# A change to a kernel

A Trainium2 kernel in Tile. Each change is traced through the code before it is run; then its result is given, and at the end why.

## The inputs

From the reference program:

~~~python
kernel_name = 'mk_gnn_ffn_d4_gnn_r8_32a928'
~~~

The reference program's inputs, by name, type and shape:

~~~text
x: float32 [256, 768]
src: int32 [4096]
dst: int32 [4096]
edge_type_3: int32 [4096]
L0_gnn_query_embs: float32 [8, 64, 768]
L0_gnn_W_rel1: float32 [3, 768, 768]
L0_gnn_W_root1: float32 [768, 768]
L0_gnn_b1: float32 [768]
L0_gnn_W_rel2: float32 [3, 768, 768]
L0_gnn_W_root2: float32 [768, 768]
L0_gnn_b2: float32 [768]
L0_gnn_Wg: float32 [768, 1536]
L0_gnn_bg: float32 [768]
L0_gnn_Wq: float32 [768, 1536]
L0_gnn_bq: float32 [768]
L0_ffn_g1: float32 [768]
L0_ffn_b1: float32 [768]
L0_ffn_g2: float32 [768]
L0_ffn_b2: float32 [768]
L0_ffn_Wr: float32 [768]
L0_ffn_br: float32 []
L0_ffn_Wq: float32 [768, 768]
L0_ffn_bq: float32 [768]
L0_ffn_Wk: float32 [768, 768]
L0_ffn_bk: float32 [768]
L0_ffn_Wv: float32 [768, 768]
L0_ffn_bv: float32 [768]
L0_ffn_Wo: float32 [768, 768]
L0_ffn_bo: float32 [768]
L0_ffn_Wm: float32 [768, 768]
L0_ffn_bm: float32 [768]
L0_ffn_W1: float32 [768, 384]
L0_ffn_bf1: float32 [384]
L0_ffn_W2: float32 [384, 768]
L0_ffn_bf2: float32 [768]
L1_gnn_W1: float32 [768, 1024]
L1_gnn_a_src1: float32 [4, 256]
L1_gnn_a_dst1: float32 [4, 256]
L1_gnn_b1: float32 [1024]
L1_gnn_g1: float32 [1024]
L1_gnn_be1: float32 [1024]
L1_gnn_Wr1: float32 [768, 1024]
L1_gnn_br1: float32 [1024]
L1_gnn_W2: float32 [1024, 768]
L1_gnn_a_src2: float32 [1, 768]
L1_gnn_a_dst2: float32 [1, 768]
L1_gnn_b2: float32 [768]
L1_gnn_g2: float32 [768]
L1_gnn_be2: float32 [768]
L1_gnn_Wr2: float32 [1024, 768]
L1_gnn_br2: float32 [768]
L1_ffn_Wr: float32 [8, 768]
L1_ffn_Wi: float32 [8, 384, 768]
L1_ffn_bi: float32 [8, 384]
L1_ffn_Wo: float32 [8, 768, 384]
L1_ffn_bo: float32 [8, 768]
L2_gnn_W1: float32 [1024, 768]
L2_gnn_att_src1: float32 [8, 128]
L2_gnn_att_dst1: float32 [8, 128]
L2_gnn_b1: float32 [1024]
L2_gnn_W2: float32 [768, 1024]
L2_gnn_att_src2: float32 [1, 768]
L2_gnn_att_dst2: float32 [1, 768]
L2_gnn_b2: float32 [768]
L2_ffn_gate_w: float32 [8, 768]
L2_ffn_gate_b: float32 [8]
L2_ffn_W1: float32 [8, 768, 768]
L2_ffn_B1: float32 [8, 768]
L2_ffn_W3: float32 [8, 768, 768]
L2_ffn_B3: float32 [8, 768]
L2_ffn_W2: float32 [8, 384, 768]
L2_ffn_B2: float32 [8, 768]
L2_ffn_Ws1: float32 [768, 768]
L2_ffn_Bs1: float32 [768]
L2_ffn_Ws3: float32 [768, 768]
L2_ffn_Bs3: float32 [768]
L2_ffn_Ws2: float32 [384, 768]
L2_ffn_Bs2: float32 [768]
L3_gnn_W: float32 [64, 64]
L3_gnn_attn_l: float32 [1, 12, 64]
L3_gnn_attn_r: float32 [1, 12, 64]
L3_gnn_W_res: float32 [64, 64]
L3_ffn_W_qkv: float32 [2304, 768]
L3_ffn_b_qkv: float32 [2304]
L3_ffn_W_gate: float32 [8, 768]
L3_ffn_b_gate: float32 [8]
L3_ffn_A: float32 [8, 16, 768]
L3_ffn_B_lora: float32 [8, 2304, 16]
L3_ffn_W_proj: float32 [768, 768]
L3_ffn_b_proj: float32 [768]
~~~

## The kernel

This version passes the check below. Parts that the changes do not touch are left out, as marked.

~~~python
from contextlib import ExitStack
import concourse.bass as bass
import concourse.tile as tile
from concourse import mybir
from concourse._compat import with_exitstack
from concourse.masks import make_identity
F32 = mybir.dt.float32
BF16 = mybir.dt.bfloat16
F16 = mybir.dt.float16
I32 = mybir.dt.int32
AF = mybir.ActivationFunctionType
OP = mybir.AluOpType
AX = mybir.AxisListType
P = 128
N = 256
NC = 2
D = 768
KD = D // P
NE = 4096
NREL = 3
NB, LQ = 8, 64
NPB = N // NB
EPS = 1e-5
BIG = 1e30
QSCALE = 0.125
COLS = [
# ... lines 27 to 32 left out
COL_AT = {}
NCOL = 0
# ... lines 35 to 37 left out
SMALL = [("L0_ffn_br", 1), ("L2_ffn_gate_b", 8), ("L3_ffn_b_gate", 8)]
SMALL_AT = {}
NSMALL = 0
# ... lines 41 to 44 left out
def graph_ffn_stack_kernel(ctx: ExitStack, tc: tile.TileContext, a: dict, out: bass.AP):
    nc = tc.nc
    const = ctx.enter_context(tc.tile_pool(name="const", bufs=1))
    small = ctx.enter_context(tc.tile_pool(name="small", bufs=3))
    wpool = ctx.enter_context(tc.tile_pool(name="weights", bufs=4))
    pools = {}
    def psum_pools(stack, banks, pairs):
        pools["ps"] = stack.enter_context(tc.tile_pool(name="psum", bufs=banks, space=bass.MemoryType.PSUM))
        pools["acc"] = stack.enter_context(tc.tile_pool(name="psacc", bufs=pairs, space=bass.MemoryType.PSUM))
    def bank(name="ps"):
        return pools["ps"].tile([P, 512], F32, tag="ps", name=name)
    def acc2(name="acc"):
        return pools["acc"].tile([P, 2, 512], F32, tag="acc", name=name)
    first_psum = ExitStack()
    psum_pools(first_psum, 2, 3)
    def st(shape, name, dtype=F32):
        return small.tile(shape, dtype, tag=name, name=name)
    def load_w(src, name):
        K, M = src.shape
        kc = K // P
        view = src.rearrange("(c p) n -> p c n", p=P)
        if kc * M <= KD * D:
            t = wpool.tile([P, kc, M], F32, tag="w", name=name)
            nc.sync.dma_start(t, view)
            return lambda k, lo, hi: t[:, k, lo:hi]
        if kc > KD:
            h = kc // 2
            ts = []
            for i in range(2):
                t = wpool.tile([P, h, M], F32, tag="w", name=f"{name}_{i}")
                nc.sync.dma_start(t, view[:, i * h:(i + 1) * h, :])
                ts.append(t)
            return lambda k, lo, hi: ts[k // h][:, k % h, lo:hi]
        h = M // 2
        ts = []
        for i in range(2):
            t = wpool.tile([P, kc, h], F32, tag="w", name=f"{name}_{i}")
            nc.sync.dma_start(t, view[:, :, i * h:(i + 1) * h])
            ts.append(t)
        return lambda k, lo, hi: ts[lo // h][:, k, lo - (lo // h) * h:hi - (lo // h) * h]
    def mm_t(ps, w, lo, xT, kcs, start=True, stop=True):
        for k in range(kcs):
            nc.tensor.matmul(ps, w(k, lo, lo + P), xT[:, k, :], start=start and k == 0, stop=stop and k == kcs - 1)
    def mm_n(acc, w, xT, kcs, c, m, stop=True):
        h = m // 2
        for i in range(2):
            for k in range(kcs):
                nc.tensor.matmul(acc[:, i, :h], xT[:, k, c * P:(c + 1) * P], w(k, i * h, (i + 1) * h),
                                 start=k == 0, stop=stop and k == kcs - 1)
    def halves(t):
        return t.rearrange("p (a n) -> p a n", a=2)
    x = const.tile([P, NC, D], F32, name="x")
    nc.sync.dma_start(x, a["x"].rearrange("(c p) d -> p c d", p=P))
    ids = const.tile([P, 3, NE // P], I32, name="ids")
    for i, n in enumerate(("src", "dst", "edge_type_3")):
        nc.sync.dma_start(ids[:, i, :], a[n].rearrange("(p c) -> p c", p=P))
    cols = const.tile([P, NCOL], F32, name="cols")
    nc.gpsimd.dma_start(cols, a["cols"])
    smalls = const.tile([P, NSMALL], F32, name="smalls")
    nc.gpsimd.dma_start(smalls, a["smalls"].partition_broadcast(P))
    def col(name, i):
        at = COL_AT[name] + i
        return cols[:, at:at + 1]
    qcols = const.tile([P, 2, KD], F32, name="qcols")
    for i, n in enumerate(("L0_ffn_bq", "L3_ffn_b_qkv")):
        nc.vector.tensor_scalar(qcols[:, i, :], cols[:, COL_AT[n]:COL_AT[n] + KD], QSCALE, None, op0=OP.mult)
    ident = const.tile([P, P], F32, name="ident")
    make_identity(nc, ident)
    ones = const.tile([P, P], F32, name="ones")
    nc.vector.memset(ones, 1.0)
    tri_i = const.tile([P, 8, 8], I32, name="tri_i")
    nc.gpsimd.iota(tri_i, pattern=[[1, 8], [-1, 8]], base=0, channel_multiplier=0)
    tri = const.tile([P, 8, 8], F32, name="tri")
    nc.vector.tensor_scalar(tri, tri_i, 0.0, None, op0=OP.is_gt)
    eps_t = const.tile([P, 1], F32, name="eps_t")
    nc.vector.memset(eps_t, EPS)
    def layernorm(src, dst, d, g=None, b=None):
        nch = 2
        w = d // nch
        stats = st([P, NC, nch, 6], "ln_stats")
        mv = st([P, NC, 2], "ln_mv")
        rs = st([P, NC], "ln_rs")
        for c in range(NC):
            for j in range(nch):
                nc.vector.bn_stats(stats[:, c, j, :], src[:, c, j * w:(j + 1) * w])
            nc.vector.bn_aggr(mv[:, c, :], stats[:, c, :, :])
        nc.scalar.activation(rs, mv[:, :, 1], AF.Sqrt, bias=eps_t)
        nc.vector.reciprocal(rs, rs)
        for c in range(NC):
            nc.vector.tensor_scalar(dst[:, c, :], src[:, c, :], mv[:, c, 0:1], rs[:, c:c + 1],
                                    op0=OP.subtract, op1=OP.mult)
            if g is not None:
                nc.vector.tensor_tensor(dst[:, c, :], dst[:, c, :], g, OP.mult)
                nc.vector.tensor_tensor(dst[:, c, :], dst[:, c, :], b, OP.add)
    def to_t(src, dst, kcs):
        for k in range(0, kcs, 2):
            ps = bank("ps_tr").rearrange("p (k n) -> p k n", k=2)
            for j in range(2):
                for c in range(NC):
                    nc.tensor.transpose(ps[:, j, c * P:(c + 1) * P], src[:, c, (k + j) * P:(k + j + 1) * P], ident)
            nc.scalar.copy(dst[:, k:k + 2, :], ps)
    def row_bcast(dst, col_of, n):
        for i in range(0, n, 2):
            w = min(2, n - i)
            ps = bank("ps_row").rearrange("p (k n) -> p k n", k=2)
            for j in range(w):
                for c in range(NC):
                    nc.tensor.matmul(ps[:, j, c * P:(c + 1) * P], col_of(c, i + j).to_broadcast([P, P]), ident,
                                     start=True, stop=True)
            nc.scalar.copy(dst[:, i:i + w, :], ps[:, :w, :])
# ... lines 155 to 168 left out
    def softmax8(v):
        m = st([P, NC], "sm_m")
        nc.vector.tensor_reduce(m, v, AX.X, OP.max)
        nc.vector.tensor_tensor(v, v, m[:, :, None].to_broadcast([P, NC, 8]), OP.subtract)
        nc.scalar.activation(v, v, AF.Exp)
    def normalize8(v):
        s = st([P, NC], "sm_s")
        nc.vector.tensor_reduce(s, v, AX.X, OP.add)
        nc.vector.reciprocal(s, s)
        nc.vector.tensor_tensor(v, v, s[:, :, None].to_broadcast([P, NC, 8]), OP.mult)
    def router(xT, wr):
        wrt = st([P, KD, 8], "router_w")
        nc.sync.dma_start(wrt, wr.rearrange("(c p) e -> p c e", p=P))
        ps = bank("ps_router")
        for c in range(NC):
            for k in range(KD):
                nc.tensor.matmul(ps[:, c * 8:(c + 1) * 8], xT[:, k, c * P:(c + 1) * P], wrt[:, k, :],
                                 start=k == 0, stop=k == KD - 1)
        lg = st([P, NC, 8], "router_l")
        nc.vector.tensor_copy(lg, ps[:, :16].rearrange("p (c e) -> p c e", c=NC))
        return lg
    def attention(pool, qT, kT, v, ctxT):
        def weigh(hp):
            acc = acc2("lg_acc")
            lg = acc.rearrange("p j (c n) -> p j c n", c=NC)
            for c in range(NC):
                for j in range(2):
                    r = slice(j * 64, (j + 1) * 64)
                    nc.tensor.matmul(lg[:, j, c, :], qT[r, hp, c * P:(c + 1) * P], kT[r, hp, :], start=True, stop=True)
            m = st([P, 2, NC], "at_m")
            nc.vector.tensor_reduce(m, lg, AX.X, OP.max, negate=True)
            pr = pool.tile([P, 2, NC, N], F32, tag="at_p", name="at_p", bufs=3)
            s = st([P, 2, NC], "at_s")
# ... lines 202 to 210 left out
        def mix(hp, pr):
            pt = pool.tile([P, 2, NC, N], F32, tag="at_pt", name="at_pt", bufs=2)
# ... lines 213 to 230 left out
    def gat(pool, xl, H, C, asrc, adst, cnt, neg, clamp, post):
        hc = H * C
        a2 = st([P, 2, NC, H], f"gat_a{H}")
        for w, row in enumerate((asrc, adst)):
            for c in range(NC):
                tmp = pool.tile([P, hc], F32, tag="gat_tmp", name="gat_tmp")
                nc.vector.tensor_tensor(tmp, xl[:, c, :], row, OP.mult)
                nc.vector.tensor_reduce(a2[:, w, c, :], tmp.rearrange("p (h c) -> p h c", h=H), AX.X, OP.add)
        arow = pool.tile([P, H, N], F32, tag="gat_row", name="gat_row", bufs=1)
        row_bcast(arow, lambda c, i: a2[:, 0, c, i:i + 1], H)
        for d in range(NC):
            z = pool.tile([P, H, N], F32, tag="gat_z", name="gat_z", bufs=2)
            e = pool.tile([P, H, N], F32, tag="gat_e", name="gat_e", bufs=1 if H > 8 else 2)
# ... lines 244 to 256 left out
            pt = pool.tile([P, H, NC, P], F32, tag="gat_z", name="gat_pt", bufs=2)
# ... lines 258 to 274 left out
    def scaled(dst, acc, rs, H, C):
        half = H * C // 2
        if H == 1:
            nc.vector.tensor_scalar(halves(dst), acc[:, :, :half], rs, None, op0=OP.mult)
            return
        h2 = H // 2
        for i in range(2):
            nc.vector.tensor_tensor(
                dst[:, i * half:(i + 1) * half].rearrange("p (h c) -> p h c", h=h2),
                acc[:, i, :half].rearrange("p (h c) -> p h c", h=h2),
                rs[:, i * h2:(i + 1) * h2, None].to_broadcast([P, h2, C]), OP.mult)
    rel_ctx = ExitStack()
    relT = rel_ctx.enter_context(tc.tile_pool(name="relp", bufs=1)).tile([P, NC, NREL, N], F32, name="relT")
    cnt = const.tile([P, NC, N], F32, name="cnt")
    pin = tc.keep_in_program_order
    with tc.tile_pool(name="g0", bufs=1) as g0, tc.tile_pool(name="g0t", bufs=3) as g0t, \
            tc.tile_pool(name="g0w", bufs=5) as g0w:
        def wtile(name, shape):
            n = shape[0] * shape[1]
            return g0w.tile([P, 2048], F32, tag="z", name=name)[:, :n].rearrange("p (a b) -> p a b", a=shape[0])
        xn = wtile("xn", (NC, D))
        layernorm(x, xn, D)
        hT = g0t.tile([P, KD, N], F32, tag="t", name="xT")
        to_t(xn, hT, KD)
        def z_of(w, hT, z, c):
            acc = acc2("z_acc")
            mm_n(acc, w, hT, KD, c, D)
            nc.scalar.copy(halves(z[:, c, :]), acc[:, :, :384])
        ws = [load_w(a["L0_gnn_W_rel1"][r], "w_rel") for r in range(NREL)]
        w_root = load_w(a["L0_gnn_W_root1"], "w_root")
        qT = g0.tile([P, KD, NB * LQ], F32, name="qT")
        nc.sync.dma_start(qT, a["L0_gnn_qT"].rearrange("(c p) n -> p c n", p=P))
        bg = g0.tile([P, KD], F32, name="bg")
        nc.sync.dma_start(bg, a["L0_gnn_bg"].rearrange("(c p) -> p c", p=P))
        zs0 = [wtile("z", (NC, D)) for _ in range(NREL)]
        pieces = [(r, c) for r in range(NREL) for c in range(NC)]
        with tc.tile_pool(name="graph", bufs=1) as gp, tc.tile_pool(name="onehot", bufs=5) as oh:
            iota_i = gp.tile([P, NREL * N], I32, name="iota_i")
            nc.gpsimd.iota(iota_i, pattern=[[1, NREL * N]], base=0, channel_multiplier=0)
            idf = gp.tile([P, 3, NE // P], F32, name="idf")
            nc.vector.tensor_copy(idf, ids)
            key = gp.tile([P, NE // P], F32, name="key")
            nc.vector.scalar_tensor_tensor(key, idf[:, 2, :], float(N), idf[:, 1, :], op0=OP.mult, op1=OP.add)
            iota_h = gp.tile([P, NREL * N], F16, name="iota_h")
# ... lines 319 to 321 left out
            for e in range(NE // P):
                src1 = oh.tile([P, N], BF16, name="src1")
                nc.vector.tensor_scalar(src1, iota_h[:, :N], idf[:, 0, e:e + 1], None, op0=OP.is_equal)
                key1 = oh.tile([P, NREL * N], BF16, name="key1")
# ... lines 326 to 330 left out
                if e % 8 == 7:
                    r, c = pieces.pop(0)
                    z_of(ws[r], hT, zs0[r], c)
            for s in range(NC):
                nc.vector.tensor_copy(halves(relT[:, s, :, :].rearrange("p r n -> p (r n)")), accs[s][:, :, :384])
            deg = acc2("deg")
# ... lines 337 to 341 left out
            allT = gp.tile([P, NC, N], F32, name="allT")
            nc.vector.tensor_tensor(allT, relT[:, :, 0, :], relT[:, :, 1, :], OP.add)
            nc.vector.tensor_tensor(allT, allT, relT[:, :, 2, :], OP.add)
            rdeg = gp.tile([P, NREL, N], F32, name="rdeg")
# ... lines 346 to 349 left out
            for r, c in pieces:
                z_of(ws[r], hT, zs0[r], c)
# ... lines 352 to 357 left out
        gt = gate_ctx.enter_context(tc.tile_pool(name="gate", bufs=1))
        ga = gt.tile([P, NB, D], BF16, name="ga")
        gb = gt.tile([P, 2, NB, D], BF16, name="gb")
        sela = gt.tile([P, 8, LQ], BF16, name="sela")
        selb = gt.tile([P, 2, 8, LQ], BF16, name="selb")
# ... lines 363 to 365 left out
        nodes = gt.tile([P, 16], F32, name="nodes")
# ... lines 367 to 371 left out
        def split3(ps, w, name):
            t = g0w.tile([P, 2048], F32, tag="z", name=name)
            rest = t[:, :w]
            parts = t[:, D:D + 3 * w // 2].bitcast(BF16).rearrange("p (s d) -> p s d", s=3)
            if w == D:
                first, r2 = halves(parts[:, 0, :]), halves(rest)
            else:
                first, r2 = parts[:, 0, :], rest
            nc.scalar.copy(first, ps)
            nc.vector.tensor_tensor(r2, ps, first, OP.subtract)
            nc.scalar.copy(parts[:, 1, :], rest)
            nc.vector.tensor_tensor(parts[:, 2, :], rest, parts[:, 1, :], OP.subtract)
            return parts
        def qg_steps(w, halves_of):
            for c, i in halves_of:
                fs = slice(i * 384, (i + 1) * 384)
                ps = bank("ps_qg")[:, :384]
                for k in range(KD):
                    pin(nc.tensor.matmul(ps, qT[:, k, c * P:(c + 1) * P], w(k, i * 384, (i + 1) * 384),
                                         start=k == 0, stop=k == KD - 1))
                    if k == KD - 1:
                        parts = split3(ps, 384, "qg")
                        for j in range(2):
                            b, r = c * 2 + j, slice(j * 64, (j + 1) * 64)
                            nc.sync.dma_start(ga[0:64, b, fs], parts[r, 0, :])
                            nc.sync.dma_start(ga[64:P, b, fs], parts[r, 1, :])
                            for u in range(2):
                                nc.sync.dma_start(gb[0:64, u, b, fs], parts[r, 2, :])
                    yield
        for layer in range(2):
            bias = ("L0_gnn_b1", "L0_gnn_b2")[layer]
            if layer == 0:
                zs, w = zs0, w_root
            else:
                zs = []
                for r in range(NREL):
                    w = load_w(a["L0_gnn_W_rel2"][r], "w_rel")
                    z = wtile("z", (NC, D))
                    for c in range(NC):
                        z_of(w, hT, z, c)
                    zs.append(z)
                w = load_w(a["L0_gnn_W_root2"], "w_root")
            gT = g0t.tile([P, KD, N], F32, tag="t", name="gT")
            for o in range(KD):
                ps = bank("ps_rgcn")[:, :N]
                mm_t(ps, w, o * P, hT, KD, stop=False)
# ... lines 418 to 422 left out
            hT = gT
            later = iter(())
            if layer == 0:
                w_gb = load_w(a["L0_gnn_WgBT"], "w_gb")
                todo = [(c, i) for c in range(NB // 2) for i in range(2)]
                for _ in qg_steps(w_gb, todo[:3]):
                    pass
                later = qg_steps(w_gb, todo[3:])
            w = load_w(a["L0_gnn_WgAT"], "w_ga")
            for c in range(NC):
                acc = acc2("hg_acc")
                mm_n(acc, w, hT, KD, c, D)
                parts = split3(acc[:, :, :384], D, "hg")
                for j in range(4):
                    for u in range(2):
                        for i in range(3):
                            n0 = j * NPB + u * 16
                            nc.sync.dma_start(gb[64 + i * 16:80 + i * 16, u, c * 4 + j, :], parts[n0:n0 + 16, i, :])
            qiT = g0t.tile([P, KD, N], F32, tag="t", name="qiT")
            q_ps = {}
            def form(b, f):
                fs = slice(f * P, (f + 1) * P)
                g = wtile("gate", (NPB, LQ))
                for u in range(2):
                    acc = acc2("gate_acc")
                    for i in range(2):
                        pin(nc.tensor.matmul(acc[:, i, :], ga[:, b, fs], sela, start=True, stop=False))
                        pin(nc.tensor.matmul(acc[:, i, :], gb[0:112, u, b, fs], selb[0:112, i], start=False, stop=True))
                    next(later, None)
                    pin(nc.scalar.activation(g[:, u * 16:(u + 1) * 16, :].rearrange("p n l -> p (n l)"),
                                             acc.rearrange("p a n -> p (a n)"), AF.Sigmoid, bias=bg[:, f:f + 1]))
                return g
            def total(b, f, g):
                pin(nc.vector.tensor_reduce(qiT[:, f, b * NPB:(b + 1) * NPB], g, AX.X, OP.add))
            units = [(b, f) for b in range(NB) for f in range(KD)]
            waiting = []
            for n, (b, f) in enumerate(units):
                if f == 0:
                    q_ps[b] = bank("ps_q")[:, :KD * LQ].rearrange("p (k l) -> p k l", k=KD)
                    nc.scalar.copy(q_ps[b], qT[:, :, b * LQ:(b + 1) * LQ])
                g = form(b, f)
                if n % 3 != 2:
                    q = qT[:, f, None, b * LQ:(b + 1) * LQ].to_broadcast([P, NPB, LQ])
                    pin(nc.gpsimd.tensor_tensor(g, g, q, OP.mult))
                    waiting.append((b, f, g))
                    continue
                late, waiting = waiting, []
                if n > 2:
                    total(*before)
                total(*late[0])
                pin(nc.vector.tensor_tensor(g, g, q_ps[b][:, f, None, :].to_broadcast([P, NPB, LQ]), OP.mult))
# ... lines 474 to 476 left out
            wa = load_w(a["L0_gnn_WqAT"], "w_qa")
            wb = load_w(a["L0_gnn_WqBT"], "w_qb")
            nT = g0t.tile([P, KD, N], F32, tag="t", name="nT")
            for o in range(KD):
                ps = bank("ps_alpha")[:, :N]
                mm_t(ps, wa, o * P, hT, KD, stop=False)
                mm_t(ps, wb, o * P, qiT, KD, start=False)
                two = wtile("two", (2, N))
                al, th = two[:, 0, :], two[:, 1, :]
                nc.scalar.activation(al, ps, AF.Sigmoid, bias=col("L0_gnn_bq", o))
                nc.scalar.activation(th, qiT[:, o, :], AF.Tanh)
                nc.vector.tensor_tensor(th, th, hT[:, o, :], OP.subtract)
                nc.vector.tensor_tensor(th, th, al, OP.mult)
                nc.vector.tensor_tensor(nT[:, o, :], th, hT[:, o, :], OP.add)
            hT = nT
        gate_ctx.close()
        for c in range(NC):
            acc = acc2("h_acc")
            for k in range(KD):
                nc.tensor.transpose(acc[:, k // 3, (k % 3) * P:(k % 3 + 1) * P], hT[:, k, c * P:(c + 1) * P], ident)
            nc.vector.tensor_tensor(halves(x[:, c, :]), acc[:, :, :384], halves(x[:, c, :]), OP.add)
    first_psum.close()
    psum_pools(ctx, 4, 2)
    rel_ctx.close()
    rows = ctx.enter_context(tc.tile_pool(name="rows", bufs=6))
    masks = ctx.enter_context(tc.tile_pool(name="masks", bufs=1))
    neg = masks.tile([P, NC, N], F32, name="neg")
    cnt1 = masks.tile([P, NC, N], F32, name="cnt1")
    neg1 = masks.tile([P, NC, N], F32, name="neg1")
    def row(name):
        src = a[name]
        t = rows.tile([P, 1024], F32, tag="row", name="row")[:, :src.shape[0]]
        nc.gpsimd.dma_start(t, src.partition_broadcast(P))
        return t
    with tc.tile_pool(name="f0", bufs=4) as f0, tc.tile_pool(name="f0t", bufs=5) as f0t, \
            tc.tile_pool(name="f0a", bufs=3) as f0a:
        def nat(name):
            return f0.tile([P, NC, D], F32, tag="nat", name=name)
        def tr(name):
            return f0t.tile([P, KD, N], F32, tag="t", name=name)
# ... lines 517 to 520 left out
        nT = tr("nT")
        to_t(nrm, nT, KD)
        before = f0a.tile([P, NC, N], F32, name="before", bufs=1)
        for c in range(NC):
            bi = f0a.tile([P, N], I32, name="before_i", bufs=2)
            nc.gpsimd.iota(bi, pattern=[[1, N]], base=-c * P, channel_multiplier=-1)
            nc.vector.tensor_scalar(before[:, c, :], bi, 0.0, None, op0=OP.is_lt)
        ps = bank("ps_score")[:, :N]
        for k in range(KD):
            nc.tensor.matmul(ps, col("L0_ffn_Wr", k).to_broadcast([P, P]), nT[:, k, :], start=k == 0, stop=k == KD - 1)
        sc = f0a.tile([P, N], F32, name="sc", bufs=1)
        at = SMALL_AT["L0_ffn_br"]
        nc.scalar.activation(sc, ps, AF.Sigmoid, bias=smalls[:, at:at + 1])
        own = f0a.tile([P, NC], F32, name="own", bufs=1)
        mask = f0a.tile([P, NC], F32, name="mask", bufs=1)
        keep = f0a.tile([P, NC], F32, name="keep", bufs=1)
        wcol = f0a.tile([P, NC], F32, name="wcol", bufs=1)
        for c in range(NC):
            t1 = f0a.tile([P, N], F32, name="t1", bufs=2)
            t2 = f0a.tile([P, N], F32, name="t2", bufs=2)
# ... lines 541 to 554 left out
        ps = bank("ps_pool")
# ... lines 556 to 559 left out
        pooled = f0a.tile([P, KD], F32, name="pooled", bufs=1)
# ... lines 561 to 623 left out
    with tc.tile_pool(name="g1", bufs=1) as g1, tc.tile_pool(name="g1a", bufs=2) as g1a:
        hc = 1024
        xn = g1.tile([P, NC, D], F32, name="xn1")
        layernorm(x, xn, D)
        h0T = g1.tile([P, KD, N], F32, name="h0T")
        to_t(xn, h0T, KD)
        w = load_w(a["L1_gnn_W1"], "w_g1")
        xl = g1.tile([P, NC, hc], F32, name="xl1")
# ... lines 632 to 635 left out
        h1 = g1.tile([P, NC, hc], F32, name="h1")
        asrc, adst, b1 = row("L1_gnn_a_src1"), row("L1_gnn_a_dst1"), row("L1_gnn_b1")
        def post(d, acc, rs):
            scaled(h1[:, d, :], acc, rs, 4, 256)
            nc.vector.tensor_tensor(h1[:, d, :], h1[:, d, :], b1, OP.add)
# ... lines 641 to 649 left out
        h1T = g1.tile([P, 8, N], F32, name="h1T")
        to_t(h1, h1T, 8)
        w = load_w(a["L1_gnn_W2"], "w_g2")
        xl2 = g1.tile([P, NC, D], F32, name="xl2")
# ... lines 654 to 657 left out
        h2 = g1.tile([P, NC, D], F32, name="h2")
        asrc, adst, b2 = row("L1_gnn_a_src2"), row("L1_gnn_a_dst2"), row("L1_gnn_b2")
        def post(d, acc, rs):
            scaled(h2[:, d, :], acc, rs, 1, D)
            nc.vector.tensor_tensor(h2[:, d, :], h2[:, d, :], b2, OP.add)
# ... lines 663 to 672 left out
    def add_acc(accs):
        for c in range(NC):
            nc.vector.tensor_tensor(halves(x[:, c, :]), accs[c][:, :, :384], halves(x[:, c, :]), OP.add)
    def weights_t(pool, cw, n, name):
        cwT = pool.tile([n, N], F32, name=name)
        nc.vector.memset(cwT, 1.0)
        ps = bank("ps_cw")
        for c in range(NC):
            nc.tensor.transpose(ps[:8, c * P:(c + 1) * P], cw[:, c, :], ident)
        nc.vector.tensor_copy(cwT[:8, :], ps[:8, :N])
        return cwT
    def down(accs, gT, w, first):
        for c in range(NC):
            for i in range(2):
                for k in range(3):
                    nc.tensor.matmul(accs[c][:, i, :384], gT[:, k, c * P:(c + 1) * P],
                                     w(k, i * 384, (i + 1) * 384), start=first and k == 0, stop=False)
    def down_bias(accs, cwT, b):
        for c in range(NC):
            for i in range(2):
                nc.tensor.matmul(accs[c][:, i, :384], cwT[:, c * P:(c + 1) * P], b[:, i * 384:(i + 1) * 384],
                                 start=False, stop=True)
    with tc.tile_pool(name="f1", bufs=1) as f1, tc.tile_pool(name="f1a", bufs=3) as f1a:
        xn = f1.tile([P, NC, D], F32, name="xn2")
        layernorm(x, xn, D)
        xT = f1.tile([P, KD, N], F32, name="xT2")
        to_t(xn, xT, KD)
        bo = f1.tile([8, D], F32, name="bo1")
# ... lines 701 to 706 left out
        wrow = f1.tile([P, 8, N], F32, name="wrow1")
# ... lines 708 to 710 left out
        for e in range(8):
            wi = load_w(a["L1_ffn_WiT"][e], "w_i")
            wo = load_w(a["L1_ffn_WoT"][e], "w_o")
            gT = f1a.tile([P, 3, N], F32, name="gT1")
# ... lines 715 to 722 left out
    with tc.tile_pool(name="g2", bufs=1) as g2, tc.tile_pool(name="g2a", bufs=2) as g2a:
        hc = 1024
        xn = g2.tile([P, NC, D], F32, tag="n", name="xn3")
        layernorm(x, xn, D)
        xT = g2.tile([P, 8, N], F32, tag="t", name="xT3")[:, :KD, :]
        to_t(xn, xT, KD)
        w = load_w(a["L2_gnn_W1T"], "w_g3")
        xl = g2.tile([P, NC, hc], F32, tag="l", name="xl3")
# ... lines 731 to 734 left out
        h1 = g2.tile([P, NC, hc], F32, name="h3")
        asrc, adst, b1 = row("L2_gnn_att_src1"), row("L2_gnn_att_dst1"), row("L2_gnn_b1")
        def post(d, acc, rs):
            scaled(h1[:, d, :], acc, rs, 8, 128)
            nc.vector.tensor_tensor(h1[:, d, :], h1[:, d, :], b1, OP.add)
            nc.vector.tensor_scalar(h1[:, d, :], h1[:, d, :], 0.0, None, op0=OP.max)
        gat(g2a, xl, 8, 128, asrc, adst, cnt, neg, OP.add, post)
        h1T = g2.tile([P, 8, N], F32, tag="t", name="h3T")
        to_t(h1, h1T, 8)
        w = load_w(a["L2_gnn_W2T"], "w_g4")
        xl2 = g2.tile([P, NC, D], F32, tag="n", name="xl4")
# ... lines 746 to 749 left out
        h2 = g2.tile([P, NC, hc], F32, tag="l", name="h4")[:, :, :D]
        asrc, adst, b2 = row("L2_gnn_att_src2"), row("L2_gnn_att_dst2"), row("L2_gnn_b2")
        def post(d, acc, rs):
            scaled(h2[:, d, :], acc, rs, 1, D)
            nc.vector.tensor_tensor(h2[:, d, :], h2[:, d, :], b2, OP.add)
            nc.vector.tensor_tensor(x[:, d, :], x[:, d, :], h2[:, d, :], OP.add)
        gat(g2a, xl2, 1, D, asrc, adst, cnt, neg, OP.add, post)
    with tc.tile_pool(name="f2", bufs=1) as f2, tc.tile_pool(name="f2a", bufs=3) as f2a:
        xn = f2.tile([P, NC, D], F32, name="xn4")
        layernorm(x, xn, D)
        xT = f2.tile([P, KD, N], F32, name="xT4")
        to_t(xn, xT, KD)
        b2 = f2.tile([9, D], F32, name="b2")
# ... lines 763 to 767 left out
        at = SMALL_AT["L2_ffn_gate_b"]
        s8 = st([P, NC, 8], "s8")
        nc.vector.tensor_tensor(s8, cw, smalls[:, None, at:at + 8].to_broadcast([P, NC, 8]), OP.add)
        sg = st([P, NC, 4], "sg")
# ... lines 772 to 780 left out
        wrow = f2.tile([P, 8, N], F32, name="wrow2")
# ... lines 782 to 784 left out
        for e in range(9):
# ... lines 786 to 792 left out
            gT = f2a.tile([P, 3, N], F32, name="gT2")
            for o in range(3):
# ... lines 795 to 798 left out
                h = f2a.tile([P, 2, N], F32, name="hsw")
# ... lines 800 to 806 left out
                sgm = f2a.tile([P, N], F32, name="sgm")
# ... lines 808 to 815 left out
    with tc.tile_pool(name="g3", bufs=1) as g3, tc.tile_pool(name="g3a", bufs=2) as g3a:
        xn = g3.tile([P, NC, D], F32, tag="n", name="xn5")
        layernorm(x, xn, D)
        xT = g3.tile([P, KD, N], F32, name="xT5")
        to_t(xn, xT, KD)
        bd = g3.tile([P, 2, P], F32, name="bd")
# ... lines 822 to 825 left out
        ft = g3.tile([P, NC, D], F32, name="ft")
        res = g3.tile([P, NC, D], F32, name="res")
# ... lines 828 to 834 left out
        h = g3.tile([P, NC, D], F32, tag="n", name="h5")
        def post(d, acc, rs):
            scaled(h[:, d, :], acc, rs, 12, 64)
            nc.vector.tensor_tensor(h[:, d, :], h[:, d, :], res[:, d, :], OP.add)
            nc.vector.scalar_tensor_tensor(x[:, d, :], h[:, d, :], 0.0, x[:, d, :], op0=OP.max, op1=OP.add)
        gat(g3a, ft, 12, 64, row("L3_gnn_attn_l"), row("L3_gnn_attn_r"), cnt, neg, OP.max, post)
    with tc.tile_pool(name="f3", bufs=1) as f3, tc.tile_pool(name="f3a", bufs=3) as f3a:
        xn = f3.tile([P, NC, D], F32, name="xn6")
        layernorm(x, xn, D)
        xT = f3.tile([P, KD, N], F32, name="xT6")
        to_t(xn, xT, KD)
        wa = load_w(a["L3_ffn_AT"], "w_a")
        bl = f3.tile([P, 3 * D], F32, name="bl")
        nc.sync.dma_start(bl, a["L3_ffn_BT"])
        cw = router(xT, a["L3_ffn_W_gateT"])
        at = SMALL_AT["L3_ffn_b_gate"]
# ... lines 851 to 856 left out
        ad = f3.tile([P, NC, P], F32, name="ad")
        ps = bank("ps_ad").rearrange("p (c n) -> p c n", c=4)
# ... lines 859 to 865 left out
        adT = f3.tile([P, N], F32, name="adT")
        ps = bank("ps_adT")[:, :N]
# ... lines 868 to 870 left out
        aT = f3.tile([P, KD, N], F32, name="aT6")
        kT = f3.tile([P, KD, N], F32, name="kT6")
# ... lines 873 to 883 left out
        v = f3.tile([P, NC, D], F32, name="v6")
# ... lines 885 to 895 left out
        cT = f3.tile([P, KD, N], F32, name="cT6")
# ... lines 897 to 908 left out
    def split(w, axis):
        return np.concatenate([np.take(w, range(0, w.shape[axis], 2), axis), np.take(w, range(1, w.shape[axis], 2), axis)], axis)
# ... lines 911 to 949 left out
def kernel(**inputs):
# ... lines 951 to 954 left out
    for name, v in _laid_out(inputs).items():
        arrays[f"in_{name}"] = v
        args[name] = nc.dram_tensor(f"in_{name}", v.shape, mybir.dt.from_np(v.dtype), kind="ExternalInput").ap()
    out = nc.dram_tensor("out_0", (N, D), F32, kind="ExternalOutput").ap()
# ... lines 959 to 963 left out
~~~

## The check

Each version is built for the chip and then run in the instruction-level simulator with its race detector on. The run must end, and the outputs must be finite and agree with the reference within bounds. A version can fail by a data race, a semaphore race, a deadlock, NaN or inf, wrong values, a read of memory that it has not written, or a refusal by the build. The simulator fills memory that was never written with NaN and refuses most reads of bytes that still belong to an earlier tile. Tile gives a tile its slot at its first write; tiles of one tag take their slots in the order in which the code first writes them, while other ready work may be reordered; a deadlock over slots is found when the kernel is built. The race detector takes semaphore waits and drains, with what follows from them, as order. Queue order serves between TensorE's matmuls and transposes, except in the row-tile case below; on another engine it does not order a compute instruction's write after an earlier compute instruction's read, whatever the distance. It also counts as data races, when nothing orders them, two engines on one PSUM bank and 32-partition quadrant, reads included; two matmuls from different row tiles of one tiling mode into one bank and quadrant; and two Pool instructions in which different Q7 cores both read or both write the same 16 partitions, the cores being counted from each operand's start partition. A wait on an engine's compute instruction covers its earlier compute instructions. Most reads of SBUF or PSUM bytes last written under another tensor's name are refused, padding included.

## Change 1, to the kernel above

~~~diff
--- before.py
+++ after.py
@@ -45,20 +45,20 @@
 def graph_ffn_stack_kernel(ctx: ExitStack, tc: tile.TileContext, a: dict, out: bass.AP):
     nc = tc.nc
     const = ctx.enter_context(tc.tile_pool(name="const", bufs=1))
-    small = ctx.enter_context(tc.tile_pool(name="small", bufs=3))
+    small = ctx.enter_context(tc.tile_pool(name="small", bufs=2))
     wpool = ctx.enter_context(tc.tile_pool(name="weights", bufs=4))
-    pools = {}
-    def psum_pools(stack, banks, pairs):
-        pools["ps"] = stack.enter_context(tc.tile_pool(name="psum", bufs=banks, space=bass.MemoryType.PSUM))
-        pools["acc"] = stack.enter_context(tc.tile_pool(name="psacc", bufs=pairs, space=bass.MemoryType.PSUM))
+    psum = ctx.enter_context(tc.tile_pool(name="psum", bufs=1, space=bass.MemoryType.PSUM))
+    psacc = ctx.enter_context(tc.tile_pool(name="psacc", bufs=2, space=bass.MemoryType.PSUM))
+    turn = [0]
+    def one_bank(tag, name):
+        return psum.tile([P, 512], F32, tag=tag, name=name, bufs=2 if tag == "al" else 1)
     def bank(name="ps"):
-        return pools["ps"].tile([P, 512], F32, tag="ps", name=name)
+        turn[0] += 1
+        return one_bank(("al", "sd", "al", "qy")[turn[0] % 4], name)
     def acc2(name="acc"):
-        return pools["acc"].tile([P, 2, 512], F32, tag="acc", name=name)
-    first_psum = ExitStack()
-    psum_pools(first_psum, 2, 3)
-    def st(shape, name, dtype=F32):
-        return small.tile(shape, dtype, tag=name, name=name)
+        return psacc.tile([P, 2, 512], F32, tag="acc", name=name)
+    def st(shape, name, dtype=F32, bufs=2):
+        return small.tile(shape, dtype, tag=name, name=name, bufs=bufs)
     def load_w(src, name):
         K, M = src.shape
         kc = K // P
@@ -110,8 +110,6 @@
         nc.vector.tensor_scalar(qcols[:, i, :], cols[:, COL_AT[n]:COL_AT[n] + KD], QSCALE, None, op0=OP.mult)
     ident = const.tile([P, P], F32, name="ident")
     make_identity(nc, ident)
-    ones = const.tile([P, P], F32, name="ones")
-    nc.vector.memset(ones, 1.0)
     tri_i = const.tile([P, 8, 8], I32, name="tri_i")
     nc.gpsimd.iota(tri_i, pattern=[[1, 8], [-1, 8]], base=0, channel_multiplier=0)
     tri = const.tile([P, 8, 8], F32, name="tri")
@@ -195,10 +193,10 @@
                 for j in range(2):
                     r = slice(j * 64, (j + 1) * 64)
                     nc.tensor.matmul(lg[:, j, c, :], qT[r, hp, c * P:(c + 1) * P], kT[r, hp, :], start=True, stop=True)
-            m = st([P, 2, NC], "at_m")
+            m = st([P, 2, NC], "at_m", bufs=3)
             nc.vector.tensor_reduce(m, lg, AX.X, OP.max, negate=True)
             pr = pool.tile([P, 2, NC, N], F32, tag="at_p", name="at_p", bufs=3)
-            s = st([P, 2, NC], "at_s")
+            s = st([P, 2, NC], "at_s", bufs=3)
             for j in range(2):
                 for c in range(NC):
                     nc.scalar.activation(pr[:, j, c, :], lg[:, j, c, :], AF.Exp, bias=m[:, j, c:c + 1],
@@ -287,27 +285,34 @@
     relT = rel_ctx.enter_context(tc.tile_pool(name="relp", bufs=1)).tile([P, NC, NREL, N], F32, name="relT")
     cnt = const.tile([P, NC, N], F32, name="cnt")
     pin = tc.keep_in_program_order
-    with tc.tile_pool(name="g0", bufs=1) as g0, tc.tile_pool(name="g0t", bufs=3) as g0t, \
-            tc.tile_pool(name="g0w", bufs=5) as g0w:
+    dram = rel_ctx.enter_context(tc.tile_pool(name="dram", bufs=2, space=bass.MemoryType.DRAM))
+    with tc.tile_pool(name="g0", bufs=1) as g0, tc.tile_pool(name="g0t", bufs=2) as g0t, \
+            tc.tile_pool(name="g0s", bufs=2) as g0s, tc.tile_pool(name="g0w", bufs=5) as g0w:
         def wtile(name, shape):
             n = shape[0] * shape[1]
             return g0w.tile([P, 2048], F32, tag="z", name=name)[:, :n].rearrange("p (a b) -> p a b", a=shape[0])
+        def feature_tile(name):
+            return g0t.tile([P, KD, N], F32, tag="t", name=name)
         xn = wtile("xn", (NC, D))
         layernorm(x, xn, D)
-        hT = g0t.tile([P, KD, N], F32, tag="t", name="xT")
+        hT = feature_tile("xT")
         to_t(xn, hT, KD)
-        def z_of(w, hT, z, c):
-            acc = acc2("z_acc")
-            mm_n(acc, w, hT, KD, c, D)
-            nc.scalar.copy(halves(z[:, c, :]), acc[:, :, :384])
+        def z_of(w, hT, z, c, i):
+            ps = bank("ps_z")[:, :384]
+            for k in range(KD):
+                nc.tensor.matmul(ps, hT[:, k, c * P:(c + 1) * P], w(k, i * 384, (i + 1) * 384),
+                                 start=k == 0, stop=k == KD - 1)
+            nc.scalar.copy(z[:, c, i * 384:(i + 1) * 384], ps)
         ws = [load_w(a["L0_gnn_W_rel1"][r], "w_rel") for r in range(NREL)]
         w_root = load_w(a["L0_gnn_W_root1"], "w_root")
         qT = g0.tile([P, KD, NB * LQ], F32, name="qT")
         nc.sync.dma_start(qT, a["L0_gnn_qT"].rearrange("(c p) n -> p c n", p=P))
         bg = g0.tile([P, KD], F32, name="bg")
         nc.sync.dma_start(bg, a["L0_gnn_bg"].rearrange("(c p) -> p c", p=P))
-        zs0 = [wtile("z", (NC, D)) for _ in range(NREL)]
-        pieces = [(r, c) for r in range(NREL) for c in range(NC)]
+        w_gb = load_w(a["L0_gnn_WgBT"], "w_gb")
+        w_ga = load_w(a["L0_gnn_WgAT"], "w_ga")
+        zs = [wtile("z", (NC, D)) for _ in range(NREL)]
+        pieces = [(r, c, i) for r in range(NREL) for c in range(NC) for i in range(2)]
         with tc.tile_pool(name="graph", bufs=1) as gp, tc.tile_pool(name="onehot", bufs=5) as oh:
             iota_i = gp.tile([P, NREL * N], I32, name="iota_i")
             nc.gpsimd.iota(iota_i, pattern=[[1, NREL * N]], base=0, channel_multiplier=0)
@@ -328,11 +333,13 @@
                     for i in range(2):
                         nc.tensor.matmul(accs[s][:, i, :384], src1[:, s * P:(s + 1) * P], key1[:, i * 384:(i + 1) * 384],
                                          start=e == 0, stop=e == last)
-                if e % 8 == 7:
-                    r, c = pieces.pop(0)
-                    z_of(ws[r], hT, zs0[r], c)
+                if e % 4 == 3:
+                    r, c, i = pieces.pop(0)
+                    z_of(ws[r], hT, zs[r], c, i)
             for s in range(NC):
                 nc.vector.tensor_copy(halves(relT[:, s, :, :].rearrange("p r n -> p (r n)")), accs[s][:, :, :384])
+            ones = gp.tile([P, P], F32, name="ones")
+            nc.vector.memset(ones, 1.0)
             deg = acc2("deg")
             for i in range(2):
                 for s in range(NC):
@@ -347,8 +354,8 @@
             nc.vector.reciprocal(rdeg, rdeg)
             for s in range(NC):
                 nc.vector.tensor_tensor(relT[:, s, :, :], relT[:, s, :, :], rdeg, OP.mult)
-            for r, c in pieces:
-                z_of(ws[r], hT, zs0[r], c)
+            for r, c, i in pieces:
+                z_of(ws[r], hT, zs[r], c, i)
             ps = bank("ps_cnt").rearrange("p (d n) -> p d n", d=NC)
             for d in range(NC):
                 for s in range(NC):
@@ -369,78 +376,132 @@
         for i in range(2):
             nc.vector.tensor_copy(selb[0:64, i], ident[0:64, None, 0:64].to_broadcast([64, 8, LQ]))
             nc.vector.tensor_copy(selb[64:P, i], nodes[64:P, i * 8:(i + 1) * 8, None].to_broadcast([64, 8, LQ]))
-        def split3(ps, w, name):
-            t = g0w.tile([P, 2048], F32, tag="z", name=name)
-            rest = t[:, :w]
-            parts = t[:, D:D + 3 * w // 2].bitcast(BF16).rearrange("p (s d) -> p s d", s=3)
-            if w == D:
-                first, r2 = halves(parts[:, 0, :]), halves(rest)
-            else:
-                first, r2 = parts[:, 0, :], rest
-            nc.scalar.copy(first, ps)
-            nc.vector.tensor_tensor(r2, ps, first, OP.subtract)
-            nc.scalar.copy(parts[:, 1, :], rest)
-            nc.vector.tensor_tensor(parts[:, 2, :], rest, parts[:, 1, :], OP.subtract)
+        def split3(ps, name):
+            t = g0s.tile([P, 576], F32, tag="stg", name=name)
+            parts = t.bitcast(BF16).rearrange("p (s d) -> p s d", s=3)
+            nc.scalar.copy(parts[:, 0, :], ps)
+            nc.vector.tensor_tensor(ps, ps, parts[:, 0, :], OP.subtract)
+            nc.scalar.copy(parts[:, 1, :], ps)
+            nc.vector.tensor_tensor(parts[:, 2, :], ps, parts[:, 1, :], OP.subtract)
             return parts
-        def qg_steps(w, halves_of):
-            for c, i in halves_of:
-                fs = slice(i * 384, (i + 1) * 384)
-                ps = bank("ps_qg")[:, :384]
+        def q_terms(w, c, i):
+            fs = slice(i * 384, (i + 1) * 384)
+            ps = one_bank("sd", "ps_qg")[:, :384]
+            for k in range(KD):
+                pin(nc.tensor.matmul(ps, qT[:, k, c * P:(c + 1) * P], w(k, i * 384, (i + 1) * 384),
+                                     start=k == 0, stop=k == KD - 1))
+                if k < KD - 1:
+                    yield
+            parts = split3(ps, "qg")
+            for j in range(2):
+                b, r = c * 2 + j, slice(j * 64, (j + 1) * 64)
+                nc.sync.dma_start(ga[0:64, b, fs], parts[r, 0, :])
+                nc.sync.dma_start(ga[64:P, b, fs], parts[r, 1, :])
+                for u in range(2):
+                    nc.sync.dma_start(gb[0:64, u, b, fs], parts[r, 2, :])
+            yield
+        def node_terms(w, hT, c, i):
+            fs = slice(i * 384, (i + 1) * 384)
+            ps = one_bank("sd", "ps_hg")[:, :384]
+            for k in range(KD):
+                pin(nc.tensor.matmul(ps, hT[:, k, c * P:(c + 1) * P], w(k, i * 384, (i + 1) * 384),
+                                     start=k == 0, stop=k == KD - 1))
+                if k < KD - 1:
+                    yield
+            parts = split3(ps, "hg")
+            rows = dram.tile([P, 3, 384], BF16, tag="rows", name="hg_rows")
+            nc.sync.dma_start(rows, parts)
+            j0 = 0
+            if c == 0:
+                j0 = 1
+                for u in range(2):
+                    for s in range(3):
+                        nc.sync.dma_start(gb[64 + s * 16:80 + s * 16, u, 0, fs], parts[u * 16:(u + 1) * 16, s, :])
+            v = rows.rearrange("(j u n) s d -> u s n j d", j=4, u=2)
+            for u in range(2):
+                for s in range(3):
+                    nc.sync.dma_start(gb[64 + s * 16:80 + s * 16, u, c * 4 + j0:(c + 1) * 4, fs], v[u, s][:, j0:, :])
+            yield
+        al_ps = {}
+        def alpha_nodes(w, hT, c):
+            al_ps[c] = [one_bank("al", "ps_alpha")[:, :384] for _ in range(2)]
+            for i in range(2):
                 for k in range(KD):
-                    pin(nc.tensor.matmul(ps, qT[:, k, c * P:(c + 1) * P], w(k, i * 384, (i + 1) * 384),
-                                         start=k == 0, stop=k == KD - 1))
-                    if k == KD - 1:
-                        parts = split3(ps, 384, "qg")
-                        for j in range(2):
-                            b, r = c * 2 + j, slice(j * 64, (j + 1) * 64)
-                            nc.sync.dma_start(ga[0:64, b, fs], parts[r, 0, :])
-                            nc.sync.dma_start(ga[64:P, b, fs], parts[r, 1, :])
-                            for u in range(2):
-                                nc.sync.dma_start(gb[0:64, u, b, fs], parts[r, 2, :])
+                    pin(nc.tensor.matmul(al_ps[c][i], hT[:, k, c * P:(c + 1) * P], w(k, i * 384, (i + 1) * 384),
+                                         start=k == 0, stop=False))
                     yield
+        def alpha_gates(w, qiT, c, fs):
+            for f in fs:
+                for i in range(2):
+                    pin(nc.tensor.matmul(al_ps[c][i], qiT[:, f, c * P:(c + 1) * P], w(f, i * 384, (i + 1) * 384),
+                                         start=False, stop=f == KD - 1))
+                    yield
+        def blend(hT, qiT, nT, qy, c):
+            cs = slice(c * P, (c + 1) * P)
+            als = []
+            for t in range(2):
+                als.append(g0s.tile([P, 576], F32, tag="stg", name="al")[:, :384])
+                nc.scalar.copy(als[t], al_ps[c][t])
+            for t in range(2):
+                ks = slice(t * 3, t * 3 + 3)
+                sg = one_bank("sd", "ps_blend")[:, :384].rearrange("p (k n) -> p k n", k=3)
+                for k in range(3):
+                    pin(nc.tensor.transpose(sg[:, k, :], als[t][:, k * P:(k + 1) * P], ident))
+                th = qy[:, P:].rearrange("p (k n) -> p k n", k=3)
+                nc.scalar.activation(th, qiT[:, ks, cs], AF.Tanh)
+                nc.vector.tensor_tensor(nT[:, ks, cs], th, hT[:, ks, cs], OP.subtract)
+                for k in range(3):
+                    nc.scalar.activation(sg[:, k, :], sg[:, k, :], AF.Sigmoid, bias=col("L0_gnn_bq", t * 3 + k))
+                nc.vector.tensor_tensor(th, sg, nT[:, ks, cs], OP.mult)
+                nc.vector.tensor_tensor(nT[:, ks, cs], th, hT[:, ks, cs], OP.add)
+                yield
+        def residual(hT, c):
+            for t in range(2):
+                ps = one_bank("sd", "ps_h")[:, :384]
+                for k in range(3):
+                    pin(nc.tensor.transpose(ps[:, k * P:(k + 1) * P], hT[:, t * 3 + k, c * P:(c + 1) * P], ident))
+                xs = x[:, c, t * 384:(t + 1) * 384]
+                nc.vector.tensor_tensor(xs, ps, xs, OP.add)
+                yield
+        def run(*gens):
+            for g in gens:
+                for _ in g:
+                    pass
+        def chained(*gens):
+            for g in gens:
+                yield from g
         for layer in range(2):
             bias = ("L0_gnn_b1", "L0_gnn_b2")[layer]
             if layer == 0:
-                zs, w = zs0, w_root
-            else:
-                zs = []
-                for r in range(NREL):
-                    w = load_w(a["L0_gnn_W_rel2"][r], "w_rel")
-                    z = wtile("z", (NC, D))
-                    for c in range(NC):
-                        z_of(w, hT, z, c)
-                    zs.append(z)
-                w = load_w(a["L0_gnn_W_root2"], "w_root")
-            gT = g0t.tile([P, KD, N], F32, tag="t", name="gT")
+                run(q_terms(w_gb, 0, 0), q_terms(w_gb, 0, 1))
+            gT = feature_tile("gT")
             for o in range(KD):
                 ps = bank("ps_rgcn")[:, :N]
-                mm_t(ps, w, o * P, hT, KD, stop=False)
+                mm_t(ps, w_root, o * P, hT, KD, stop=False)
                 for r in range(NREL):
                     for s in range(NC):
                         nc.tensor.matmul(ps, zs[r][:, s, o * P:(o + 1) * P], relT[:, s, r, :],
                                          start=False, stop=r == NREL - 1 and s == NC - 1)
                 nc.scalar.activation(gT[:, o, :], ps, AF.Relu, bias=col(bias, o))
-            hT = gT
-            later = iter(())
+            run(node_terms(w_ga, gT, 0, 0), node_terms(w_ga, gT, 0, 1))
+            wa = load_w(a["L0_gnn_WqAT"], "w_qa")
+            wb = load_w(a["L0_gnn_WqBT"], "w_qb")
+            qiT = g0.tile([P, KD, N], F32, tag="qiT", name="qiT")
+            nT = feature_tile("nT")
+            qy = one_bank("qy", "ps_qy")
             if layer == 0:
-                w_gb = load_w(a["L0_gnn_WgBT"], "w_gb")
-                todo = [(c, i) for c in range(NB // 2) for i in range(2)]
-                for _ in qg_steps(w_gb, todo[:3]):
-                    pass
-                later = qg_steps(w_gb, todo[3:])
-            w = load_w(a["L0_gnn_WgAT"], "w_ga")
-            for c in range(NC):
-                acc = acc2("hg_acc")
-                mm_n(acc, w, hT, KD, c, D)
-                parts = split3(acc[:, :, :384], D, "hg")
-                for j in range(4):
-                    for u in range(2):
-                        for i in range(3):
-                            n0 = j * NPB + u * 16
-                            nc.sync.dma_start(gb[64 + i * 16:80 + i * 16, u, c * 4 + j, :], parts[n0:n0 + 16, i, :])
-            qiT = g0t.tile([P, KD, N], F32, tag="t", name="qiT")
-            q_ps = {}
-            def form(b, f):
+                ws = [load_w(a["L0_gnn_W_rel2"][r], "w_rel") for r in range(NREL)]
+                first = chained(q_terms(w_gb, 1, 0), q_terms(w_gb, 1, 1), node_terms(w_ga, gT, 1, 0),
+                                q_terms(w_gb, 2, 0), q_terms(w_gb, 3, 0), node_terms(w_ga, gT, 1, 1),
+                                q_terms(w_gb, 2, 1), q_terms(w_gb, 3, 1))
+                second = chained(alpha_nodes(wa, gT, 0), alpha_gates(wb, qiT, 0, range(KD)),
+                                 blend(gT, qiT, nT, qy, 0), alpha_nodes(wa, gT, 1),
+                                 alpha_gates(wb, qiT, 1, range(KD - 1)))
+            else:
+                first = chained(node_terms(w_ga, gT, 1, 0), node_terms(w_ga, gT, 1, 1), alpha_nodes(wa, gT, 0))
+                second = chained(alpha_gates(wb, qiT, 0, range(KD)), blend(gT, qiT, nT, qy, 0), residual(nT, 0),
+                                 alpha_nodes(wa, gT, 1), alpha_gates(wb, qiT, 1, range(KD - 1)))
+            def form(b, f, side):
                 fs = slice(f * P, (f + 1) * P)
                 g = wtile("gate", (NPB, LQ))
                 for u in range(2):
@@ -448,55 +509,48 @@
                     for i in range(2):
                         pin(nc.tensor.matmul(acc[:, i, :], ga[:, b, fs], sela, start=True, stop=False))
                         pin(nc.tensor.matmul(acc[:, i, :], gb[0:112, u, b, fs], selb[0:112, i], start=False, stop=True))
-                    next(later, None)
+                    next(side, None)
                     pin(nc.scalar.activation(g[:, u * 16:(u + 1) * 16, :].rearrange("p n l -> p (n l)"),
                                              acc.rearrange("p a n -> p (a n)"), AF.Sigmoid, bias=bg[:, f:f + 1]))
                 return g
             def total(b, f, g):
                 pin(nc.vector.tensor_reduce(qiT[:, f, b * NPB:(b + 1) * NPB], g, AX.X, OP.add))
-            units = [(b, f) for b in range(NB) for f in range(KD)]
-            waiting = []
-            for n, (b, f) in enumerate(units):
-                if f == 0:
-                    q_ps[b] = bank("ps_q")[:, :KD * LQ].rearrange("p (k l) -> p k l", k=KD)
-                    nc.scalar.copy(q_ps[b], qT[:, :, b * LQ:(b + 1) * LQ])
-                g = form(b, f)
+            half = NB // 2
+            units = [(b, f, first) for b in range(half) for f in range(KD)]
+            units += [(b, f, second) for f in range(KD) for b in range(half, NB)]
+            waiting, before = [], None
+            for n, (b, f, side) in enumerate(units):
+                q = qT[:, f, b * LQ:(b + 1) * LQ]
+                if n % 3 == 2:
+                    at = (n // 3) % 2 * LQ
+                    q_ps = qy[:, at:at + LQ]
+                    nc.scalar.copy(q_ps, q)
+                g = form(b, f, side)
                 if n % 3 != 2:
-                    q = qT[:, f, None, b * LQ:(b + 1) * LQ].to_broadcast([P, NPB, LQ])
-                    pin(nc.gpsimd.tensor_tensor(g, g, q, OP.mult))
+                    pin(nc.gpsimd.tensor_tensor(g, g, q[:, None, :].to_broadcast([P, NPB, LQ]), OP.mult))
                     waiting.append((b, f, g))
                     continue
                 late, waiting = waiting, []
-                if n > 2:
+                if before is not None:
                     total(*before)
                 total(*late[0])
-                pin(nc.vector.tensor_tensor(g, g, q_ps[b][:, f, None, :].to_broadcast([P, NPB, LQ]), OP.mult))
+                pin(nc.vector.tensor_tensor(g, g, q_ps[:, None, :].to_broadcast([P, NPB, LQ]), OP.mult))
                 total(b, f, g)
                 before = late[1]
             total(*before)
-            wa = load_w(a["L0_gnn_WqAT"], "w_qa")
-            wb = load_w(a["L0_gnn_WqBT"], "w_qb")
-            nT = g0t.tile([P, KD, N], F32, tag="t", name="nT")
-            for o in range(KD):
-                ps = bank("ps_alpha")[:, :N]
-                mm_t(ps, wa, o * P, hT, KD, stop=False)
-                mm_t(ps, wb, o * P, qiT, KD, start=False)
-                two = wtile("two", (2, N))
-                al, th = two[:, 0, :], two[:, 1, :]
-                nc.scalar.activation(al, ps, AF.Sigmoid, bias=col("L0_gnn_bq", o))
-                nc.scalar.activation(th, qiT[:, o, :], AF.Tanh)
-                nc.vector.tensor_tensor(th, th, hT[:, o, :], OP.subtract)
-                nc.vector.tensor_tensor(th, th, al, OP.mult)
-                nc.vector.tensor_tensor(nT[:, o, :], th, hT[:, o, :], OP.add)
+            run(second, alpha_gates(wb, qiT, 1, [KD - 1]), blend(gT, qiT, nT, qy, 1))
             hT = nT
+            if layer == 0:
+                w_root = load_w(a["L0_gnn_W_root2"], "w_root")
+                w_ga = load_w(a["L0_gnn_WgAT"], "w_ga")
+                zs = [wtile("z", (NC, D)) for _ in range(NREL)]
+                for c in range(NC):
+                    for r in range(NREL):
+                        for i in range(2):
+                            z_of(ws[r], hT, zs[r], c, i)
+            else:
+                run(residual(hT, 1))
         gate_ctx.close()
-        for c in range(NC):
-            acc = acc2("h_acc")
-            for k in range(KD):
-                nc.tensor.transpose(acc[:, k // 3, (k % 3) * P:(k % 3 + 1) * P], hT[:, k, c * P:(c + 1) * P], ident)
-            nc.vector.tensor_tensor(halves(x[:, c, :]), acc[:, :, :384], halves(x[:, c, :]), OP.add)
-    first_psum.close()
-    psum_pools(ctx, 4, 2)
     rel_ctx.close()
     rows = ctx.enter_context(tc.tile_pool(name="rows", bufs=6))
     masks = ctx.enter_context(tc.tile_pool(name="masks", bufs=1))
~~~

### Trace

**Step 1. Inventory.**
- Pools: `small` goes from 3 buffers to 2, with `at_m` and `at_s` kept at 3. PSUM gets tags `al` (2 banks), `sd` (1), `qy` (1) and `acc` (2 pairs). `bank()` rotates over `al, sd, al, qy`.
- `ones` moves into the `graph` pool.
- A DRAM pool is added; `g0t` goes from 3 to 2; `g0s` is new (`stg`, 576 floats, 2 buffers); `qiT` moves to `g0`, tag `qiT`, 1 buffer.
- `z_of` now works in 384-column halves, giving 12 pieces. `w_gb` and `w_ga` load early.
- `split3` subtracts in PSUM. `q_terms`, `node_terms`, `alpha_nodes`, `alpha_gates`, `blend` and `residual` become generators stepped from `form`.
- Units: b 0..3 with f inner use `first`; then f outer with b 4..7 use `second`.
- Alpha is computed node-major and transposed. The residual moves into layer 1, and the second PSUM setup is removed.

**Step 2. PSUM count.** `al` 2 + `sd` 1 + `qy` 1 = 4 banks, and `acc` is 2 pairs = 4 banks, so 8 of 8. The 384-column fp32 halves are 1536 bytes, inside one bank. In the edge phase `accs` holds both pairs (its creation is left out) and `z_of` now uses single banks, so it needs no third pair. This closes.

**Step 3. Operands of the new PSUM work.** `nc.vector.tensor_tensor(ps, ps, parts[:, 0, :], OP.subtract)` has one PSUM input and writes fp32. In `blend`, `tensor_tensor(nT, th, hT)` has `th` in PSUM and `hT` in SBUF, and `tensor_tensor(th, sg, nT)` has `sg` in PSUM and `nT` in SBUF. The Trainium skill's PSUM page allows at most one PSUM tensor input per VectorE instruction; each has one. The Pool multiply reads `g` and `qT`, both SBUF. `stg` holds 576 floats = 1152 bf16 = 3 × 384. These close.

**Step 4. Weight slots.** Loads 1 to 4 are `ws[0..2]` and `w_root`. `w_gb` and `w_ga` need `ws[0]` and `ws[1]` released, which pieces 1 to 8 do. `wa` and `wb` take the slots of `ws[2]` and `w_root`, free after the pieces and the gT loop. The next three relation weights wait for `w_gb`, `w_ga` and then `wa`, whose last users are in `first` and in the second `alpha_nodes`; none of those needs the new weights. The later `w_root` waits for `wb`, and the new `w_ga` for a relation weight consumed by `z_of`. No cycle appears.

**Step 5. Does `first` fill its operands in time, layer 0?** `q_terms` yields 5 + 1 = 6 times, and `node_terms` 6. Eight generators give 48 steps, and 24 units × 2 calls give 48. `run` supplies q chunk 0 and node half 0 beforehand, serving b = 0 and 1. Calls 0 to 11 run q chunk 1 during b = 0, before b = 2. Chunks 2 and 3 and node half 1 end at call 47, at n = 23, and b = 4 starts at n = 24. The last yield stands after the DMAs, so they are issued. In layer 1, the two `node_terms` take 12 calls and `alpha_nodes` 12, also in time. This closes.

**Step 6. DRAM round trip.** `rows` is [128, 3, 384], viewed as (j u n) with 4·2·16 = 128. For c = 0 the direct DMAs write block 0, and `v[u, s][:, 1:, :]` writes blocks 1 to 3; for c = 1 all four come from `v`. Destination shapes [16, 3, 384] and [16, 4, 384] match. Gate coverage is complete.

**Step 7. When are the gate totals written?** With n counted over all 48 units, n % 3 == 2 totals the held `before`, then `late[0]`, then itself, and holds `late[1]`. At n = 2: totals 0 and 2, holds 1. At n = 23: totals 19, 21 and 23, holds 22. At n = 26: totals 22, 24 and 26. At n = 44: totals 40, 42 and 44, holds 43. At n = 47 `form` is called first, and only afterwards does `total(*before)` write unit 43. In the second half, unit 24 + 4f + (b − 4) = 43 is f = 4, b = 7, which writes `qiT[:, 4, 224:256]`.

**Step 8. When does layer 0 read those totals?** `second` takes calls 0–11 for `alpha_nodes(…, 0)`, 12–23 for the gates of c = 0, 24–25 for `blend`, 26–37 for `alpha_nodes(…, 1)`, and 38–47 for the gates of c = 1, f = 0..4. Unit n makes calls 2(n−24) and 2(n−24)+1.
- The c = 0 gates start at n = 30, after unit 22's total at n = 26. Closed.
- c = 1, f = 0 falls at n = 43; its units 24..27 were totalled by n = 29. Closed.
- c = 1, f = 3 uses calls 44 and 45 at n = 46; its last unit, 39, was totalled at n = 41. Closed.
- c = 1, f = 4 uses calls 46 and 47, at n = 47. `form` calls `next(side, None)` there, so `matmul(al_ps[c][i], qiT[:, f, c * P:(c + 1) * P], …)` reads columns 128..255 of f = 4. Unit 43 is totalled after `form` returns. Columns 224..255 have no writer before this read.

**Step 9. Can anything else write or order those bytes?** `qiT` is fresh in layer 0 and written only by `total`; no memset exists. Dependencies follow program order, so the later `tensor_reduce` becomes a write after a read, not a producer. Both instructions are also pinned in program order. The read therefore meets unwritten bytes on every schedule.

**Step 10. Layer 1.** `second` is gates 0–11, `blend` 12–13, `residual` 14–15, `alpha_nodes` 16–27, gates of c = 1 28–37. f = 3 is read at n = 41, before that trip's totals of 37 and 39. f = 4 is read at n = 42, while unit 43 has not even been formed. The same fault is larger here, on a fresh tile in the reused `qiT` slot. The c = 0 gates read f = 4 at n = 28, after unit 22's total at n = 26, and are sound.

**Step 11. Remaining places.** `qy` holds `q_ps` in columns 0..127 and `th` in 128..511 of one tile, so cross-engine use of that bank is ordered by Tile's bank tracking. `stg` has two slots for the two `als`, after both `split3` users of `first` have issued their DMAs. Whether left-out lines use `ones` beyond the graph pool cannot be seen. The SBUF total cannot be formed; `qiT` moving out offsets the third `t` buffer, and `g0s` adds 4608 bytes.

**Step 12. Weighing.** No build refusal, slot cycle or unordered bank access was found. The certain fault is the f = 4 gate matmul of c = 1 in layer 0, which reads `qiT[:, 4, 224:256]` before `total(7, 4, …)` writes it. NaN would be the consequence of the same read, so the forecast is a read of unwritten memory.

Verdict before the run: it reads memory that it has not written, or goes out of bounds (chance of passing: 4 in 100).

### Result

The version read memory that it had not written, or went out of bounds.

~~~text
RuntimeError: Attempt to read data for sbuf tensor qiT_755 (id: 116) accessed memory that's partially uninitialized
~~~

## Trying a fix

Steps 8 and 10 found it. The message's qiT_755 (id: 116), an SBUF tensor, is partially uninitialized when a c = 1 gate matmul reads it before total. The cut must suit layer 1 too: f = 3, 4 and 5 must wait until after the loop.

~~~diff
--- before.py
+++ after.py
@@ -497,9 +497,9 @@
                 second = chained(alpha_nodes(wa, gT, 0), alpha_gates(wb, qiT, 0, range(KD)),
                                  blend(gT, qiT, nT, qy, 0), alpha_nodes(wa, gT, 1),
-                                 alpha_gates(wb, qiT, 1, range(KD - 1)))
+                                 alpha_gates(wb, qiT, 1, range(KD - 3)))
             else:
                 first = chained(node_terms(w_ga, gT, 1, 0), node_terms(w_ga, gT, 1, 1), alpha_nodes(wa, gT, 0))
                 second = chained(alpha_gates(wb, qiT, 0, range(KD)), blend(gT, qiT, nT, qy, 0), residual(nT, 0),
-                                 alpha_nodes(wa, gT, 1), alpha_gates(wb, qiT, 1, range(KD - 1)))
+                                 alpha_nodes(wa, gT, 1), alpha_gates(wb, qiT, 1, range(KD - 3)))
             def form(b, f, side):
                 fs = slice(f * P, (f + 1) * P)
@@ -539,5 +539,5 @@
                 before = late[1]
             total(*before)
-            run(second, alpha_gates(wb, qiT, 1, [KD - 1]), blend(gT, qiT, nT, qy, 1))
+            run(second, alpha_gates(wb, qiT, 1, range(KD - 3, KD)), blend(gT, qiT, nT, qy, 1))
             hT = nT
             if layer == 0:
~~~

For c = 1, f = 0, 1 and 2 are fully totalled at n = 29, 35 and 38. Their reads now come at n = 43 to 45 in layer 0 and 38 to 40 in layer 1; the others follow the last total. Start, stop, accumulation order and slot counts stay as they were. The remaining risk is a fault that the early stop hid, in layer 1 or in the later phases with ones and the rotated banks, whose left-out lines cannot be checked. Chance of passing: 83 in 100.

The patched version passed the check.

The pass confirms the order: in both layers the c = 1 gate matmuls now read only totalled columns. The patched version was not run on a chip. It cures the fault, but in layer 0 it also takes the sound f = 3 matmuls out of the loop. The message names only the tile; the reader and the layer come from the count. The cause's "f = 3, 4 and 5 must wait until after the loop" is false for f = 3: unit 39 is totalled at n = 41, so layer 0's read at n = 46 was sound, and layer 1 could read from n = 42. No run tested the layer 1 hunk alone.

## Why change 1 failed

Program order decides, by the code and the check's rule on unwritten memory: a read issued before its producer gets no dependency on it, and Tile takes the later `tensor_reduce` as a write after the read. Before the change, the alpha matmuls stood after `total(*before)`. On a chip (not run), by the code, the matmul would consume whatever SBUF held, and alpha for those nodes would be wrong.

The trace in hindsight. Steps 7 to 9 decided it, and the recount agrees with them and with step 10. The patched version issues none of the early reads (f = 4 in layer 0, f = 3 and 4 in layer 1): f = 3 to 5 of c = 1 follow the last total in both layers. Its pass, the build included, settles the doubts on slots, space and `ones`; step 2 (`accs`) and step 11 (`ones`) leaned on left-out lines.

To carry over. When work is moved into a generator stepped from inside a software-pipelined loop, count the step at which each read is issued against the trip in which its delayed producer is issued, in every variant of the chain.
